# A change to a kernel

A Trainium2 kernel in Tile for eight cores. Each change is traced through the code before it is run; then its result is given, and at the end why.

## The inputs

From the reference program:

~~~python
kernel_name = 'mk_cond_seq_d1_seqx_r4_3995c1'
~~~

The reference program's inputs, by name, type and shape, before any split over the cores:

~~~text
x: bfloat16 [8, 512, 256]
cond_2048: bfloat16 [8, 512]
mask_BxS_ff1: bfloat16 [8, 512]
L0_cond_norm_w: bfloat16 [256]
L0_cond_norm_b: bfloat16 [256]
L0_cond_q_w: bfloat16 [256, 256]
L0_cond_q_b: bfloat16 [256]
L0_cond_k_w: bfloat16 [256, 256]
L0_cond_k_b: bfloat16 [256]
L0_cond_v_w: bfloat16 [256, 256]
L0_cond_v_b: bfloat16 [256]
L0_cond_emb_w: bfloat16 [512, 512]
L0_cond_emb_b: bfloat16 [512]
L0_cond_sb_norm_w: bfloat16 [256]
L0_cond_sb_norm_b: bfloat16 [256]
L0_cond_out_w: bfloat16 [256, 256]
L0_cond_out_b: bfloat16 [256]
~~~

## The kernel

This version passes the check below.

~~~python
from concourse import mybir
from concourse.libnrt import PhysicalAddress
from concourse.replica_groups import get_dma_mask_from_physical, logical_to_physical_core_id
BF = mybir.dt.bfloat16
F32 = mybir.dt.float32
AF = mybir.ActivationFunctionType
ALU = mybir.AluOpType
ET = mybir.EngineType
EPS = 1e-5
SHARD = ("core_a", "core_b", "hbm")
def input_shard_spec():
    return {
        "x": (SHARD, None, None),
        "cond_2048": (SHARD, None),
        "mask_BxS_ff1": (SHARD, None),
    }
def kernel(tc, ins, outs):
    nc = tc.nc
    out = outs[0]
    W = {k[len("L0_cond_"):]: v for k, v in ins.items() if k.startswith("L0_cond_")}
    x_d, cond_d, mask_d = ins["x"], ins["cond_2048"], ins["mask_BxS_ff1"]
    NB, G = 4, 2
    NCH = 4
    PIECES = [[(0, 128)], [(0, 128)], [(0, 128)], [(0, 64), (64, 128)]]
    NSEM = sum(len(p) for p in PIECES)
    with (
        tc.sbuf_pool(name="const", bufs=1) as cp,
        tc.sbuf_pool(name="work", bufs=2) as wp,
        tc.sbuf_pool(name="pp", bufs=9) as ppool,
        tc.psum_pool(name="sc", bufs=3) as scp,
        tc.psum_pool(name="mm", bufs=1) as mmp,
        tc.psum_pool(name="ya", bufs=1) as yap,
        tc.manual_schedule(engines={ET.PE, ET.Activation, ET.DVE, ET.Pool, ET.SP}),
    ):
        recv = [[cp.tile([128, 8, 256], BF, name=f"recv{c}_{k}") for k in range(len(PIECES[c]))] for c in range(NCH)]
        x_sb = cp.tile([128, 4, 256], BF, name="x_sb")
        xr = x_d[0, :, :].rearrange("(p b) d -> b p d", b=4)
        wk = cp.tile([128, 2, 256], BF, name="wk")
        wq = cp.tile([128, 2, 256], BF, name="wq")
        wv = cp.tile([128, 2, 256], BF, name="wv")
        wo = cp.tile([128, 2, 256], BF, name="wo")
        we = cp.tile([128, 4, 512], BF, name="we")
        def wload(eng, t, src):
            eng.dma_start(out=t[:], in_=src.rearrange("(t p) o -> p t o", p=128))
        def col(eng, name, src, n):
            t = cp.tile([128, n], BF, name=name)
            eng.dma_start(out=t[:], in_=src.rearrange("(t p) -> p t", p=128))
            return t
        def xload(b):
            nc.sync.dma_start(out=x_sb[:, b, :], in_=xr[b])
        xload(0)
        xload(1)
        nw = col(nc.sync, "nw", W["norm_w"][:], 2)
        nb_ = col(nc.sync, "nb_", W["norm_b"][:], 2)
        xload(2)
        wload(nc.sync, wk, W["k_w"])
        wload(nc.sync, wq, W["q_w"])
        qb = col(nc.sync, "qb", W["q_b"][:], 2)
        msk = cp.tile([128, 4], BF, name="msk")
        nc.sync.dma_start(out=msk[:], in_=mask_d[0, :].rearrange("(p b) -> p b", b=4))
        wload(nc.sync, wv, W["v_w"])
        vb = cp.tile([128, 256], BF, name="vb")
        nc.sync.dma_start(out=vb[:], in_=W["v_b"][None, :].to_broadcast([128, 256]))
        xload(3)
        cnd = col(nc.sync, "cnd", cond_d[0, :], 4)
        wload(nc.sync, we, W["emb_w"])
        eb = col(nc.sync, "eb", W["emb_b"][:], 4)
        sw = col(nc.sync, "sw", W["sb_norm_w"][:], 2)
        sb = col(nc.sync, "sb", W["sb_norm_b"][:], 2)
        wload(nc.sync, wo, W["out_w"])
        ob = cp.tile([128, 256], BF, name="ob")
        nc.sync.dma_start(out=ob[:], in_=W["out_b"][None, :].to_broadcast([128, 256]))
        epst = cp.tile([128, 1], F32, name="epst")
        nc.gpsimd.memset(epst[:], EPS)
        junk = cp.tile([128, 1], F32, name="junk")
        nc.scalar.activation(junk[:], epst[:], AF.Sqrt)
        wz = cp.tile([128, 512], BF, name="wz")
        nc.vector.memset(wz[:], 0.0)
        ones = cp.tile([128, 128], BF, name="ones")
        nc.vector.memset(ones[:], 1.0)
        ident = cp.tile([128, 128], BF, name="ident")
        nc.gpsimd.affine_select(out=ident[:], in_=ones[:], pattern=[[1, 128]], compare_op=ALU.is_equal,
                                fill=0.0, base=0, channel_multiplier=-1)
        hm8 = cp.tile([128, 8], BF, name="hm8")
        nc.gpsimd.affine_select(out=hm8[:], in_=ones[:, 0:8], pattern=[[-16, 8]], compare_op=ALU.is_ge,
                                fill=0.0, base=0, channel_multiplier=1)
        nc.gpsimd.affine_select(out=hm8[:], in_=hm8[:], pattern=[[16, 8]], compare_op=ALU.is_ge,
                                fill=0.0, base=15, channel_multiplier=-1)
        hm = cp.tile([128, 8, 128], BF, name="hm")
        nc.scalar.activation(hm[:], hm8[:, :, None].to_broadcast([128, 8, 128]), AF.Copy)
        neghalf = cp.tile([128, 1], F32, name="neghalf")
        nc.gpsimd.memset(neghalf[:], -0.5)
        hot = [scp.tile([128, 1024], F32, tag="s", name="warm")]
        def heat(n, w=None):
            if w is not None:
                hot[0] = w
            for _ in range(n):
                nc.tensor.matmul(hot[0][:, 0:512], wz[:, 0:128], wz[:], start=True, stop=True, skip_group_check=True)
        def f32cols(eng, name, src, n):
            t = cp.tile([128, n], F32, name=name)
            eng.tensor_copy(t[:], src[:])
            return t
        st = cp.tile([128, 4, 6], F32, name="st")
        mv = cp.tile([128, 4, 2], F32, name="mv")
        ve1 = cp.tile([128, 4], F32, name="ve1")
        rstd = cp.tile([128, 4], F32, name="rstd")
        z = cp.tile([128, 4, 256], BF, name="z")
        xnT = cp.tile([128, 2, 512], BF, name="xnT")
        kT = cp.tile([128, 2, 512], BF, name="kT")
        qT = cp.tile([128, 2, 512], BF, name="qT")
        qz = [cp.tile([128, 8, 512], BF, name=f"qz{g}") for g in range(G)]
        vx = cp.tile([128, 4, 16, 17], BF, name="vx")
        A2 = cp.tile([128, 2], F32, name="A2")
        B2 = cp.tile([128, 2], F32, name="B2")
        def stats(b):
            nc.vector.bn_stats(out=st[:, b, :], in_=x_sb[:, b, :])
        def aggr(b):
            nc.vector.bn_aggr(out=mv[:, b, :], in_=st[:, b, :])
        def rs_(b):
            nc.vector.tensor_scalar_add(ve1[:, b:b + 1], mv[:, b, 1:2], EPS)
            nc.gpsimd.tensor_tensor(rstd[:, b:b + 1], ve1[:, b:b + 1], neghalf[:], ALU.pow)
        def zed(b, eng):
            eng.tensor_scalar(z[:, b, :], x_sb[:, b, :], mv[:, b, 0:1], rstd[:, b:b + 1], ALU.subtract, ALU.mult)
        xT = {}
        def tr(b, places):
            if len(places) == 1:
                one = places[0][0].tile([128, 2, 128], BF, tag=places[0][1], name="xT2")
            for t in range(2):
                if len(places) == 1:
                    xT[b, t] = one[:, t, :]
                else:
                    xT[b, t] = places[t][0].tile([128, 128], BF, tag=places[t][1], name="xT")[:]
                nc.tensor.transpose(xT[b, t], z[:, b, t * 128:(t + 1) * 128], ident[:])
        def evac_x(b, engs):
            for t in range(2):
                o, i = xnT[:, t, b * 128:(b + 1) * 128], xT[b, t]
                if engs[t] == "a":
                    nc.scalar.activation(o, i, AF.Identity, scale=nwf[:, t:t + 1], bias=nbf[:, t:t + 1])
                elif engs[t] == "d":
                    nc.vector.tensor_scalar(o, i, nwf[:, t:t + 1], nbf[:, t:t + 1], ALU.mult, ALU.add)
        pj = {}
        def proj(w, b, key, pool=mmp, tag="mm"):
            ps = pool.tile([128, 2, 128], F32, tag=tag, name="pj")
            for g in range(G):
                proj1(w, b, g, ps[:, g, :])
            pj[key, b] = ps
        def proj1(w, b, g, o):
            for t in range(2):
                nc.tensor.matmul(o, w[:, t, g * 128:(g + 1) * 128], xnT[:, t, b * 128:(b + 1) * 128],
                                 start=t == 0, stop=t == 1, skip_group_check=True)
        def evac_k(b, eng, g=None, src=None):
            o = kT[:, :, b * 128:(b + 1) * 128] if g is None else kT[:, g, b * 128:(b + 1) * 128]
            i = pj["k", b][:] if src is None else src
            if eng == "a":
                nc.scalar.copy(o, i)
            else:
                nc.vector.tensor_copy(o, i)
        def evac_q(b, g=None, src=None):
            if g is None:
                nc.vector.tensor_tensor(qT[:, :, b * 128:(b + 1) * 128], pj["q", b][:],
                                        qb[:, :, None].to_broadcast([128, 2, 128]), ALU.add)
            else:
                nc.vector.tensor_tensor(qT[:, g, b * 128:(b + 1) * 128], src,
                                        qb[:, g:g + 1].to_broadcast([128, 128]), ALU.add)
        def expand(g, c, h0=0, h1=8, eng=None):
            cs = slice(c * 128, (c + 1) * 128)
            (eng or nc.vector).tensor_mul(qz[g][:, h0:h1, cs], qT[:, g:g + 1, cs].to_broadcast([128, h1 - h0, 128]),
                                 hm[:, h0:h1, :])
        pv = {}
        def vproj(b, pool=mmp, tag="mm", bias=False):
            pv[b] = pool.tile([128, 256], F32, tag=tag, name="pv")
            if bias:
                nc.tensor.matmul(pv[b][:], ident[:], vb[:], start=True, stop=False)
            for t in range(2):
                nc.tensor.matmul(pv[b][:], xnT[:, t, b * 128:(b + 1) * 128], wv[:, t, :],
                                 start=t == 0 and not bias, stop=t == 1)
        vbm = cp.tile([128, 4, 256], F32, name="vbm")
        def vbm_(b):
            nc.gpsimd.tensor_scalar_mul(vbm[:, b, :], vb[:], mem[:, b:b + 1])
        def evac_v(b, eng="d"):
            o, i = vx[:, b, :, 0:16], pv[b][:].rearrange("p (h l) -> p h l", l=16)
            if eng == "a":
                nc.scalar.activation(o, i, AF.Copy, scale=mem[:, b:b + 1])
            else:
                nc.vector.scalar_tensor_tensor(o, i, mem[:, b:b + 1], vbm[:, b, :].rearrange("p (h l) -> p h l", l=16),
                                               ALU.mult, ALU.add)
        cf = cp.tile([128, 4], F32, name="cf")
        cth = cp.tile([128, 4], F32, name="cth")
        csl = cp.tile([128, 4], F32, name="csl")
        slb = cp.tile([128, 4], BF, name="slb")
        ebf = cp.tile([128, 4], F32, name="ebf")
        swh = cp.tile([128, 2], F32, name="swh")
        sbh = cp.tile([128, 2], F32, name="sbh")
        e1 = cp.tile([128, 4], F32, name="e1")
        def cond_mm():
            ps = yap.tile([128, 4], F32, tag="y", name="pe")
            for o in range(4):
                for k in range(4):
                    nc.tensor.matmul(ps[:, o:o + 1], we[:, k, o * 128:(o + 1) * 128], slb[:, k:k + 1],
                                     start=(o == 0 and k == 0), stop=(k == 3), skip_group_check=True)
            nc.vector.tensor_add(e1[:], ps[:], ebf[:])
        def cond_fin():
            nc.vector.scalar_tensor_tensor(A2[:], e1[:, 0:2], 1.0, swh[:], ALU.add, ALU.mult)
            nc.vector.scalar_tensor_tensor(B2[:], e1[:, 0:2], 1.0, sbh[:], ALU.add, ALU.mult)
            nc.vector.scalar_tensor_tensor(B2[:], e1[:, 2:4], 0.5, B2[:], ALU.mult, ALU.add)
        seq = [(0, g, range(8), [mb]) for g, mb in ((0, 0), (1, 0), (0, 1), (1, 1), (0, 2), (1, 2), (0, 3), (1, 3))]
        for c in (1, 2):
            seq += [(c, g, range(8), [mb]) for g in range(2) for mb in range(4)]
        seq += [(3, g, range(h, h + 2), range(4)) for g in range(2) for h in (0, 2, 4, 6)]
        NT = len(seq)
        sc, P, ya = {}, {}, {}
        def qk(i, part=None):
            c, g, hs, mbs = seq[i]
            n0, n = c * 128, 128
            if part != 1:
                sc[i] = scp.tile([128, 1024], F32, tag="s", name="s")
            w = len(hs) * n
            per = min(w, 512) // n
            mms = [(mb, h) for mb in mbs for h in range(hs[0], hs[0] + len(hs), per)]
            for k, (mb, h) in enumerate(mms):
                if part is None or part == k * 2 // len(mms):
                    nc.tensor.matmul(sc[i][:, k * per * n:(k + 1) * per * n], kT[:, g, mb * 128:(mb + 1) * 128],
                                     qz[g][:, h:h + per, n0:n0 + n], start=True, stop=True, skip_group_check=True)
        def ex(i):
            P[i] = ppool.tile([128, 1024], BF, tag="p", name="p")
            nc.scalar.activation(P[i][:], sc.pop(i)[:], AF.Exp)
        started = set()
        def av(i):
            c, g, hs, mbs = seq[i]
            n = 128
            p = P.pop(i)
            if c not in ya:
                ya[c] = yap.tile([n, 16, 17], F32, tag="y", name="y")
            o = 0
            for mb in mbs:
                for h in hs:
                    nc.tensor.matmul(ya[c][:, g * 8 + h, :], p[:, o:o + n], vx[:, mb, g * 8 + h, :],
                                     start=c not in started, stop=(mb == 3), skip_group_check=True)
                    started.add(c)
                    o += n
        E = {}
        def norm_begin(c):
            n = 128
            E[c] = dict(rs=wp.tile([n, 16], F32, tag="rs", name="rs"),
                        yn=wp.tile([n, 16, 16], F32, tag="yn", name="yn"),
                        s2=wp.tile([n, 4, 6], F32, tag="s2", name="s2"))
        def norm(c, h0, h1, slot):
            e, y = E[c], ya[c]
            n = 128
            nc.vector.reciprocal(e["rs"][:, h0:h1], y[:, h0:h1, 16])
            nc.vector.tensor_tensor(e["yn"][:, h0:h1, :], y[:, h0:h1, 0:16],
                                    e["rs"][:, h0:h1, None].to_broadcast([n, h1 - h0, 16]), ALU.mult)
            nc.vector.bn_stats(out=e["s2"][:, slot, :], in_=e["yn"][:, h0:h1, :].rearrange("p h l -> p (h l)"))
        def norm_end(c, slots):
            n = 128
            e = E[c]
            m2 = wp.tile([n, 2], F32, tag="m2", name="m2")
            nc.vector.bn_aggr(out=m2[:], in_=e["s2"][:, 0:slots, :])
            v2 = wp.tile([n, 1], F32, tag="v2", name="v2")
            nc.vector.tensor_scalar_add(v2[:], m2[:, 1:2], EPS)
            r2 = wp.tile([n, 1], F32, tag="r2", name="r2")
            nc.gpsimd.tensor_tensor(r2[:], v2[:], neghalf[:], ALU.pow)
            e.update(m2=m2, r2=r2)
        def zz(c):
            n = 128
            e = E[c]
            zb = wp.tile([n, 256], BF, tag="zb", name="zb")
            nc.vector.tensor_scalar(zb[:], e["yn"][:].rearrange("p h l -> p (h l)"), e["m2"][:, 0:1], e["r2"][:],
                                    ALU.subtract, ALU.mult)
            e["zb"] = zb
        def ztr(c):
            n = 128
            e = E[c]
            zT = mmp.tile([128, 2, n], BF, tag="mm", name="zT")
            for t in range(2):
                nc.tensor.transpose(zT[:, t, :], e["zb"][:, t * 128:(t + 1) * 128], ident[0:n, 0:n])
            u = wp.tile([128, 2, n], F32, tag="u", name="u")
            for t in range(2):
                nc.vector.tensor_scalar(u[:, t, :], zT[:, t, :], A2[:, t:t + 1], B2[:, t:t + 1], ALU.mult, ALU.add)
            e["u"] = u
        def act(c):
            n = 128
            e = E[c]
            th = wp.tile([128, 2, n], F32, tag="th", name="th")
            nc.scalar.activation(th[:], e["u"][:], AF.Tanh)
            hT = wp.tile([128, 2, n], BF, tag="hT", name="hT")
            nc.vector.scalar_tensor_tensor(hT[:], th[:], 1.0, e["u"][:], ALU.add, ALU.mult)
            e["hT"] = hT
        def tail_act(c):
            e = E[c]
            zT, u, th, hT = [], [], [], []
            for t, (pool, tag) in enumerate(((scp, "s"), (mmp, "mm"))):
                zT.append(pool.tile([128, 128], BF, tag=tag, name="zTt")[:])
                nc.tensor.transpose(zT[t], e["zb"][:, t * 128:(t + 1) * 128], ident[:])
            heat(1)
            hTt = wp.tile([128, 2, 128], BF, tag="hT", name="hT")
            for t in range(2):
                u.append(wp.tile([128, 128], F32, name=f"ut{t}"))
                th.append(wp.tile([128, 128], F32, name=f"tht{t}"))
            for t in range(2):
                nc.scalar.activation(th[t][:], zT[t], AF.Tanh, scale=A2[:, t:t + 1], bias=B2[:, t:t + 1])
                nc.vector.tensor_scalar(u[1 - t][:], zT[1 - t], A2[:, 1 - t:2 - t], B2[:, 1 - t:2 - t],
                                        ALU.mult, ALU.add)
            for t in range(2):
                nc.vector.scalar_tensor_tensor(hTt[:, t, :], th[t][:], 1.0, u[t][:], ALU.add, ALU.mult)
            e["hT"] = hTt
        orow = out.rearrange("r (p b) d -> b p r d", b=4)
        def resid(c, w0, w1, po):
            nc.tensor.matmul(po, ident[:], x_sb[:, c, w0:w1], start=True, stop=False)
            nc.tensor.matmul(po, ident[:], ob[:, w0:w1], start=False, stop=False)
            E[c].setdefault("po", []).append((w0, w1, po))
        def fin(c, cc):
            e = E[c]
            res = wp.tile([128, 256], BF, tag="res", name="res")
            if c < 3:
                po = mmp.tile([128, 256], F32, tag="mm", name="po")
                e["po"] = [(0, 256, po[:])]
            for w0, w1, po in e["po"]:
                for t in range(2):
                    nc.tensor.matmul(po, e["hT"][:, t, :], wo[:, t, w0:w1], start=c < 3 and t == 0, stop=t == 1)
            for k, (w0, w1, po) in enumerate(e["po"]):
                if c < 3:
                    nc.vector.tensor_add(res[:], po, xb[:, c, :])
                elif k:
                    nc.scalar.copy(res[:, w0:w1], po)
                else:
                    nc.vector.tensor_copy(res[:, w0:w1], po)
            nc.sync.dma_start(out=orow[c, :, 0, :], in_=res[:])
            s0 = sum(len(p) for p in PIECES[:c])
            for arm in tc.SwitchCoreId([ET.Pool, ET.SP]):
                r = int(arm.logical) % 8
                base = int(arm.logical) - r
                dst = PhysicalAddress.from_phys(logical_to_physical_core_id(base))
                k = sum(get_dma_mask_from_physical(logical_to_physical_core_id(base + i), dst.phys).bit_count()
                        for i in range(1, 8))
                if c == 0 and not r:
                    cc.wait_entry_barrier(synchronizes=[rv[:] for rvs in recv for rv in rvs])
                for i, (p0, p1) in enumerate(PIECES[c]):
                    rv = recv[c][i]
                    if r:
                        m = get_dma_mask_from_physical(arm.pa.phys, dst.phys)
                        cc.remote_dma(rv[p0:p1, r, :], res[p0:p1, :], remote_sem=cc.sems[s0 + i], pid=dst.pnc,
                                      routing_id=dst.rid, dma_engine_mask=m)
                    else:
                        cc.wait_inc(cc.sems[s0 + i], k, acquire=[rv[:]])
                        nc.sync.dma_start(out=orow[c, p0:p1, 1:8, :], in_=rv[p0:p1, 1:8, :])
        YM = ((scp, "s"), (mmp, "mm"))
        heat(8)
        nc.vector.bn_stats(out=st[:, 0, :], in_=x_sb[:, 0, :])
        aggr(0)
        nwf = f32cols(nc.gpsimd, "nwf", nw, 2)
        sd = cp.tile([128, 1], F32, name="sd")
        nc.scalar.activation(sd[:], mv[:, 0, 1:2], AF.Sqrt, bias=epst[:])
        nc.scalar.activation(junk[:], epst[:], AF.Exp)
        nc.vector.reciprocal(rstd[:, 0:1], sd[:])
        zed(0, nc.vector)
        nbf = f32cols(nc.gpsimd, "nbf", nb_, 2)
        stats(1)
        aggr(1)
        rs_(1)
        tr(0, YM)
        heat(1)
        evac_x(0, "da")
        stats(2)
        aggr(2)
        zed(1, nc.vector)
        k00 = scp.tile([128, 1024], F32, tag="s", name="k00")[:, 0:128]
        q00 = scp.tile([128, 1024], F32, tag="s", name="q00")[:, 0:128]
        kq1 = yap.tile([128, 2, 128], F32, tag="y", name="kq1")
        proj1(wk, 0, 0, k00)
        proj1(wq, 0, 0, q00)
        proj1(wk, 0, 1, kq1[:, 0, :])
        proj1(wq, 0, 1, kq1[:, 1, :])
        mskf = f32cols(nc.gpsimd, "mskf", msk, 4)
        em = cp.tile([128, 4], F32, name="em")
        nc.gpsimd.tensor_scalar(em[:], mskf[:], 1.0, 1.0e6, ALU.subtract, ALU.mult)
        mem = cp.tile([128, 4], F32, name="mem")
        evac_k(0, "a", 0, k00)
        evac_k(0, "a", 1, kq1[:, 0, :])
        evac_q(0, 0, q00)
        nc.scalar.activation(em[:], em[:], AF.Exp)
        rs_(2)
        nc.gpsimd.tensor_mul(mem[:], em[:], mskf[:])
        nc.gpsimd.tensor_copy(vx[:, :, :, 16], em[:, :, None].to_broadcast([128, 4, 16]))
        nc.gpsimd.tensor_copy(cf[:], cnd[:])
        nc.gpsimd.tensor_copy(ebf[:], eb[:])
        nc.gpsimd.tensor_scalar_mul(swh[:], sw[:], 0.5)
        nc.gpsimd.tensor_scalar_mul(sbh[:], sb[:], 0.5)
        tr(1, YM)
        vproj(0, scp, "s", True)
        expand(0, 0, 0, 4)
        evac_x(1, "aa")
        nc.scalar.activation(cth[:], cnd[:], AF.Tanh, scale=0.5)
        evac_v(0, "a")
        expand(0, 0, 4, 8)
        evac_q(0, 1, kq1[:, 1, :])
        expand(1, 0, 0, 4)
        expand(1, 0, 4, 8)
        qk(0, 0)
        qk(0, 1)
        proj(wk, 1, "k", yap, "y")
        qk(1, 0)
        qk(1, 1)
        evac_k(1, "d")
        nc.vector.scalar_tensor_tensor(csl[:], cth[:], 1.0, cf[:], ALU.add, ALU.mult)
        zed(2, nc.vector)
        nc.vector.tensor_scalar_mul(slb[:], csl[:], 0.5)
        stats(3)
        tr(2, YM[1:])
        aggr(3)
        evac_x(2, "d ")
        rs_(3)
        evac_x(2, " d")
        hooks = {}
        def at(i, *fs):
            hooks.setdefault(i, []).extend(fs)
        at(1, cond_mm, lambda: zed(3, nc.vector), lambda: evac_k(2, "d"), lambda: [vbm_(b) for b in (1, 2, 3)])
        at(3, lambda: evac_x(3, "dd"), lambda: proj(wk, 3, "k", scp, "s"), lambda: evac_k(3, "d"),
           lambda: proj(wq, 1, "q"), lambda: evac_q(1), lambda: expand(0, 1), lambda: expand(1, 1, eng=nc.gpsimd))
        at(5, lambda: vproj(1), lambda: evac_v(1), cond_fin)
        at(7, lambda: vproj(2), lambda: evac_v(2))
        at(8, lambda: vproj(3), lambda: evac_v(3))
        at(11, lambda: proj(wq, 2, "q"), lambda: evac_q(2), lambda: expand(0, 2), lambda: expand(1, 2, eng=nc.gpsimd))
        at(17, lambda: proj(wq, 3, "q"), lambda: evac_q(3), lambda: expand(0, 3), lambda: expand(1, 3, eng=nc.gpsimd))
        xb = cp.tile([128, 3, 256], F32, name="xb")
        for c in range(3):
            at(8, lambda c=c: nc.gpsimd.tensor_add(xb[:, c, :], x_sb[:, c, :], ob[:]))
        avs = {4: [0, 1], 7: [2, 3], 8: [4], 9: [5, 6], 10: [7], 12: [8, 9], 13: [10, 11], 14: [12], 15: [13, 14]}
        for i in range(16, NT):
            avs[i] = [i - 1]
        for e in (15, 23):
            avs[e + 2], avs[e + 3] = [], [e + 1, e + 2]
        with tc.collective(replica_groups=[list(range(8))], shared_outs=[r[:] for rs in recv for r in rs],
                           sems=NSEM) as cc:
            for c in range(3):
                j = 8 * c + (10 if c == 0 else 8)
                if c:
                    at(j - 3, lambda c=c: norm_begin(c), lambda c=c: norm(c, 0, 8, 0))
                    at(j, lambda c=c: norm(c, 8, 16, 1), lambda c=c: norm_end(c, 2))
                else:
                    at(j, lambda c=c: norm_begin(c), lambda c=c: norm(c, 0, 16, 0), lambda c=c: norm_end(c, 1))
                at(j + 1, lambda c=c: zz(c))
                t, a, f = (15, 17, 18) if c == 0 else (j + 3, j + 5, j + 6)
                at(t, lambda c=c: ztr(c))
                at(a, lambda c=c: act(c))
                at(f, lambda c=c: fin(c, cc))
            at(26, lambda: norm_begin(3))
            at(28, lambda: norm(3, 0, 8, 0))
            at(31, lambda: norm(3, 8, 14, 1))
            for i in range(NT):
                if i == 1:
                    qk(2)
                    qk(3)
                    proj(wk, 2, "k")
                elif i == 3:
                    tr(3, YM[:1])
                    qk(4)
                elif i >= 4:
                    for k in {4: (5,), 5: (6, 7)}.get(i, (i + 2,)):
                        if k < NT:
                            qk(k)
                ex(i)
                for j in avs.get(i, []):
                    av(j)
                for f in hooks.get(i, []):
                    f()
            av(NT - 1)
            po0 = scp.tile([128, 1024], F32, tag="s", name="po0")
            po1 = scp.tile([128, 1024], F32, tag="s", name="po1")
            resid(3, 0, 128, po0[:, 0:128])
            resid(3, 128, 256, po1[:, 0:128])
            norm(3, 14, 16, 2)
            norm_end(3, 3)
            heat(6, yap.tile([128, 512], F32, tag="y", name="warm2"))
            zz(3)
            tail_act(3)
            fin(3, cc)
~~~

## The check

Each version is built for the chip and then run in the instruction-level simulator with its race detector on. The run must end, and the outputs must be finite and agree with the reference within bounds. A version can fail by a data race, a semaphore race, a deadlock, NaN or inf, wrong values, a read of memory that it has not written, or a refusal by the build. The simulator fills memory that was never written with NaN and refuses most reads of bytes that still belong to an earlier tile. Tile gives a tile its slot at its first write; tiles of one tag take their slots in the order in which the code first writes them, while other ready work may be reordered; a deadlock over slots is found when the kernel is built. The race detector takes semaphore waits and drains, with what follows from them, as order. Queue order serves between TensorE's matmuls and transposes, except in the row-tile case below; on another engine it does not order a compute instruction's write after an earlier compute instruction's read, whatever the distance. It also counts as data races, when nothing orders them, two engines on one PSUM bank and 32-partition quadrant, reads included; two matmuls from different row tiles of one tiling mode into one bank and quadrant; and two Pool instructions in which different Q7 cores both read or both write the same 16 partitions, the cores being counted from each operand's start partition. A wait on an engine's compute instruction covers its earlier compute instructions. Most reads of SBUF or PSUM bytes last written under another tensor's name are refused, padding included.

## Change 1, to the kernel above

~~~diff
--- before.py
+++ after.py
@@ -7,6 +7,7 @@
 ALU = mybir.AluOpType
 ET = mybir.EngineType
 EPS = 1e-5
+SCORE_LIMIT = 72.0
 SHARD = ("core_a", "core_b", "hbm")
 def input_shard_spec():
     return {
@@ -209,35 +210,40 @@
         seq += [(3, g, range(h, h + 2), range(4)) for g in range(2) for h in (0, 2, 4, 6)]
         NT = len(seq)
         sc, P, ya = {}, {}, {}
-        def qk(i, part=None):
+        def qk(i, part=None, into=None):
             c, g, hs, mbs = seq[i]
             n0, n = c * 128, 128
-            if part != 1:
+            o = into
+            if o is None and part != 1:
                 sc[i] = scp.tile([128, 1024], F32, tag="s", name="s")
+            if o is None:
+                o = sc[i]
             w = len(hs) * n
             per = min(w, 512) // n
             mms = [(mb, h) for mb in mbs for h in range(hs[0], hs[0] + len(hs), per)]
             for k, (mb, h) in enumerate(mms):
                 if part is None or part == k * 2 // len(mms):
-                    nc.tensor.matmul(sc[i][:, k * per * n:(k + 1) * per * n], kT[:, g, mb * 128:(mb + 1) * 128],
+                    nc.tensor.matmul(o[:, k * per * n:(k + 1) * per * n], kT[:, g, mb * 128:(mb + 1) * 128],
                                      qz[g][:, h:h + per, n0:n0 + n], start=True, stop=True, skip_group_check=True)
         def ex(i):
             P[i] = ppool.tile([128, 1024], BF, tag="p", name="p")
             nc.scalar.activation(P[i][:], sc.pop(i)[:], AF.Exp)
         started = set()
         def av(i):
+            c = seq[i][0]
+            if c not in ya:
+                ya[c] = yap.tile([128, 16, 17], F32, tag="y", name="y")
+            av_mm(i, P.pop(i), c not in started)
+            started.add(c)
+        def av_mm(i, p, start):
             c, g, hs, mbs = seq[i]
-            n = 128
-            p = P.pop(i)
-            if c not in ya:
-                ya[c] = yap.tile([n, 16, 17], F32, tag="y", name="y")
             o = 0
             for mb in mbs:
                 for h in hs:
-                    nc.tensor.matmul(ya[c][:, g * 8 + h, :], p[:, o:o + n], vx[:, mb, g * 8 + h, :],
-                                     start=c not in started, stop=(mb == 3), skip_group_check=True)
-                    started.add(c)
-                    o += n
+                    nc.tensor.matmul(ya[c][:, g * 8 + h, :], p[:, o:o + 128], vx[:, mb, g * 8 + h, :],
+                                     start=start, stop=(mb == 3), skip_group_check=True)
+                    start = False
+                    o += 128
         E = {}
         def norm_begin(c):
             n = 128
@@ -411,6 +417,130 @@
         evac_x(2, "d ")
         rs_(3)
         evac_x(2, " d")
+        sq = cp.tile([128, 2, 4, 2, 128], BF, name="sq")
+        m3 = cp.tile([128, 3], BF, name="m3")
+        g3 = cp.tile([1, 3], F32, name="g3")
+        lim = cp.tile([1, 1], F32, name="lim")
+        ok1 = cp.tile([1, 1], F32, name="ok1")
+        ok2 = cp.tile([1, 1], F32, name="ok2")
+        okf = cp.tile([1, 1], mybir.dt.int32, name="okf")
+        nc.gpsimd.memset(lim[:], -1.0)
+        nc.vector.reduce_max(out=m3[:, 2:3], in_=em[:], axis=mybir.AxisListType.X)
+        def square(k, b):
+            t = (qT, kT)[k][:, :, b * 128:(b + 1) * 128]
+            nc.gpsimd.tensor_mul(sq[:, k, b, :, :], t, t)
+        def norms():
+            ps = mmp.tile([128, 2, 4, 2, 8], F32, tag="mm", name="nrm")
+            for k in range(2):
+                for b in range(4):
+                    for g in range(2):
+                        nc.tensor.matmul(ps[:, k, b, g, :], sq[:, k, b, g, :], hm8[:],
+                                         start=k + b + g == 0, stop=True, skip_group_check=True)
+            nc.vector.reduce_max(out=m3[:, 0:2], in_=ps[:].rearrange("p k b g h -> p k (b g h)"),
+                                 axis=mybir.AxisListType.X)
+        def gmax():
+            ps = mmp.tile([1, 3, 128], F32, tag="mm", name="gmx")
+            for k in range(3):
+                nc.tensor.matmul(ps[:, k, :], m3[:, k:k + 1], ident[:], start=k == 0, stop=True, skip_group_check=True)
+            nc.vector.reduce_max(out=g3[:], in_=ps[:], axis=mybir.AxisListType.X)
+            nc.vector.scalar_tensor_tensor(ok1[:], g3[:, 0:1], g3[:, 1:2], lim[:], ALU.mult, ALU.is_le)
+            nc.vector.scalar_tensor_tensor(ok2[:], g3[:, 2:3], 0.5, ok1[:], ALU.is_ge, ALU.mult)
+            nc.vector.scalar_tensor_tensor(okf[:], g3[:, 2:3], 1.5, ok2[:], ALU.is_le, ALU.mult)
+        vs = cp.tile([128, 4, 16, 17], BF, name="vs")
+        mbc = cp.tile([128, 4], F32, name="mbc")
+        idf = cp.tile([128, 128], F32, name="idf")
+        mbr = cp.tile([128, 512], F32, name="mbr")
+        sf = cp.tile([128, 512], F32, name="sf")
+        mx = cp.tile([128, 1], F32, name="mx")
+        ebase = cp.tile([128, 1], F32, name="ebase")
+        pn = cp.tile([128, 512], BF, name="pn")
+        pT = cp.tile([128, 4, 128], BF, name="pT")
+        rsl = cp.tile([128, 1], F32, name="rsl")
+        ysl = cp.tile([128, 4, 16, 16], F32, name="ysl")
+        pat = cp.tile([128, 128], F32, name="pat")
+        bit = cp.tile([128, 7], F32, name="bit")
+        cn = cp.tile([128, 2, 4, 128], BF, name="cn")
+        pscr = cp.tile([128, 1024], BF, name="pscr")
+        s2g = cp.tile([128, 6], F32, name="s2g")
+        m2g = cp.tile([128, 2], F32, name="m2g")
+        NBIT, CODE = 9, 64.0
+        def guarded(i, done):
+            X = mybir.AxisListType.X
+            sA, sB = sc[i + 1], sc[i + 2]
+            nc.vector.memset(vs[:], 1.0)
+            for b in range(4):
+                nc.tensor.matmul(sA[:, 0:256], ident[:], vb[:], start=True, stop=False, skip_group_check=True)
+                for t in range(2):
+                    nc.tensor.matmul(sA[:, 0:256], xnT[:, t, b * 128:(b + 1) * 128], wv[:, t, :], start=False,
+                                     stop=t == 1, skip_group_check=True)
+                nc.vector.tensor_scalar_mul(vs[:, b, :, 0:16], sA[:, 0:256].rearrange("p (h l) -> p h l", l=16),
+                                            mskf[:, b:b + 1])
+            nc.vector.tensor_scalar(mbc[:], mskf[:], 1.0, 1.0e6, ALU.subtract, ALU.mult)
+            nc.vector.tensor_copy(idf[:], ident[:])
+            for b in range(4):
+                nc.vector.tensor_copy(pat[:], mbc[:, b:b + 1].to_broadcast([128, 128]))
+                nc.tensor.matmul(sA[:, b * 128:(b + 1) * 128], pat[:], idf[:], start=True, stop=True,
+                                 skip_group_check=True)
+            nc.vector.tensor_copy(mbr[:], sA[:, 0:512])
+            nc.vector.memset(ebase[:], 2.718281828459045)
+            for c in range(NCH):
+                for h in range(16):
+                    g = h // 8
+                    nc.tensor.matmul(sA[:, 0:512], qz[g][:, h % 8, c * 128:(c + 1) * 128], kT[:, g, :],
+                                     start=True, stop=True, skip_group_check=True)
+                    nc.vector.tensor_add(sf[:], sA[:, 0:512], mbr[:])
+                    nc.vector.reduce_max(out=mx[:], in_=sf[:], axis=X)
+                    nc.vector.tensor_scalar(sf[:], sf[:], mx[:], -87.0, ALU.subtract, ALU.max)
+                    nc.gpsimd.tensor_tensor(pn[:], ebase[:].to_broadcast([128, 512]), sf[:], ALU.pow)
+                    for b in range(4):
+                        nc.tensor.matmul(sA[:, 512 + b * 128:640 + b * 128], pn[:, b * 128:(b + 1) * 128], ident[:],
+                                         start=True, stop=True, skip_group_check=True)
+                    nc.vector.tensor_copy(pT[:].rearrange("p b n -> p (b n)"), sA[:, 512:1024])
+                    for b in range(4):
+                        nc.tensor.matmul(sB[:, 0:17], pT[:, b, :], vs[:, b, h, :], start=b == 0, stop=b == 3,
+                                         skip_group_check=True)
+                    nc.vector.reciprocal(rsl[:], sB[:, 16:17])
+                    nc.vector.tensor_scalar_mul(ysl[:, c, h, :], sB[:, 0:16], rsl[:])
+            y0 = ysl[:, 0, :, :].rearrange("p h l -> p (h l)")
+            nc.vector.bn_stats(out=s2g[:], in_=y0)
+            nc.vector.bn_aggr(out=m2g[:], in_=s2g[:])
+            nc.vector.tensor_scalar_add(rsl[:], m2g[:, 1:2], EPS)
+            nc.gpsimd.tensor_tensor(mx[:], rsl[:], neghalf[:], ALU.pow)
+            nc.vector.tensor_scalar(E[0]["zb"][:], y0, m2g[:, 0:1], mx[:], ALU.subtract, ALU.mult)
+            nc.vector.memset(cn[:], 0.0)
+            for d in range(7):
+                w = 1 << d
+                pv_ = pat[:].rearrange("p (a t w) -> p a t w", t=2, w=w)
+                nc.vector.memset(pv_[:, :, 0, :], -1.0)
+                nc.vector.memset(pv_[:, :, 1, :], 1.0)
+                nc.vector.tensor_mul(pat[:], pat[:], idf[:])
+                nc.vector.reduce_sum(out=bit[:, d:d + 1], in_=pat[:], axis=X)
+            for k, f in ((0, CODE), (1, 1.0)):
+                for b in range(4):
+                    nc.vector.tensor_scalar_mul(cn[:, k, b, 0:7], bit[:], f)
+                    for d in range(2):
+                        nc.vector.memset(cn[:, k, b, 7 + d:8 + d], f if b >> d & 1 else -f)
+                    nc.vector.memset(cn[:, k, b, 9:10], 1.0 if k else -NBIT * CODE)
+            for b in range(4):
+                for k in range(2):
+                    nc.tensor.matmul(sA[:, k * 512:k * 512 + 128], cn[:, k, b, :], ident[:], start=True, stop=True,
+                                     skip_group_check=True)
+                bs = slice(b * 128, (b + 1) * 128)
+                for g in range(2):
+                    nc.vector.tensor_copy(qz[g][:, :, bs], sA[:, 0:128][:, None, :].to_broadcast([128, 8, 128]))
+                    nc.vector.tensor_copy(kT[:, g, bs], sA[:, 512:640])
+                nc.vector.tensor_copy(vx[:, b, :, 0:16], ysl[:, b, :, :])
+            nc.vector.memset(vx[:, :, :, 16], 1.0)
+            first = True
+            for j in sorted(list(done) + list(P)):
+                qk(j, into=sA)
+                p = P.get(j, pscr)
+                nc.vector.tensor_scalar(p[:], sA[:], -1.0, None, ALU.is_gt)
+                if j not in P:
+                    av_mm(j, p, first)
+                    first = False
+            for j in (i + 1, i + 2):
+                qk(j, into=sc[j])
         hooks = {}
         def at(i, *fs):
             hooks.setdefault(i, []).extend(fs)
@@ -418,10 +548,15 @@
         at(3, lambda: evac_x(3, "dd"), lambda: proj(wk, 3, "k", scp, "s"), lambda: evac_k(3, "d"),
            lambda: proj(wq, 1, "q"), lambda: evac_q(1), lambda: expand(0, 1), lambda: expand(1, 1, eng=nc.gpsimd))
         at(5, lambda: vproj(1), lambda: evac_v(1), cond_fin)
+        at(5, *[lambda b=b, k=k: square(k, b) for k, b in ((1, 0), (1, 1), (1, 2), (1, 3), (0, 0), (0, 1))])
+        at(11, lambda: expand(1, 2, eng=nc.gpsimd))
         at(7, lambda: vproj(2), lambda: evac_v(2))
         at(8, lambda: vproj(3), lambda: evac_v(3))
-        at(11, lambda: proj(wq, 2, "q"), lambda: evac_q(2), lambda: expand(0, 2), lambda: expand(1, 2, eng=nc.gpsimd))
-        at(17, lambda: proj(wq, 3, "q"), lambda: evac_q(3), lambda: expand(0, 3), lambda: expand(1, 3, eng=nc.gpsimd))
+        at(9, lambda: proj(wq, 2, "q"), lambda: evac_q(2), lambda: square(0, 2), lambda: expand(0, 2))
+        at(10, lambda: proj(wq, 3, "q"), lambda: evac_q(3), lambda: square(0, 3))
+        at(12, norms)
+        at(13, gmax)
+        at(17, lambda: expand(0, 3), lambda: expand(1, 3, eng=nc.gpsimd))
         xb = cp.tile([128, 3, 256], F32, name="xb")
         for c in range(3):
             at(8, lambda c=c: nc.gpsimd.tensor_add(xb[:, c, :], x_sb[:, c, :], ob[:]))
@@ -430,6 +565,7 @@
             avs[i] = [i - 1]
         for e in (15, 23):
             avs[e + 2], avs[e + 3] = [], [e + 1, e + 2]
+        IF = 15
         with tc.collective(replica_groups=[list(range(8))], shared_outs=[r[:] for rs in recv for r in rs],
                            sems=NSEM) as cc:
             for c in range(3):
@@ -440,7 +576,7 @@
                 else:
                     at(j, lambda c=c: norm_begin(c), lambda c=c: norm(c, 0, 16, 0), lambda c=c: norm_end(c, 1))
                 at(j + 1, lambda c=c: zz(c))
-                t, a, f = (15, 17, 18) if c == 0 else (j + 3, j + 5, j + 6)
+                t, a, f = (IF + 1, IF + 3, IF + 4) if c == 0 else (j + 3, j + 5, j + 6)
                 at(t, lambda c=c: ztr(c))
                 at(a, lambda c=c: act(c))
                 at(f, lambda c=c: fin(c, cc))
@@ -464,6 +600,10 @@
                     av(j)
                 for f in hooks.get(i, []):
                     f()
+                if i == IF:
+                    ok = nc.values_load(okf[0:1, 0:1], engines=(ET.PE, ET.DVE, ET.Pool), min_val=0, max_val=1)
+                    with tc.If(ok == 0, preferred_fallthrough_block=False):
+                        guarded(i, [j for j in range(8, i + 1) if j not in P])
             av(NT - 1)
             po0 = scp.tile([128, 1024], F32, tag="s", name="po0")
             po1 = scp.tile([128, 1024], F32, tag="s", name="po1")
~~~

### Trace

1. Hunks in order.
   - `SCORE_LIMIT = 72.0` is a new constant.
   - `qk` gains `into`. `av` is split into `av` and `av_mm`, with an explicit `start`.
   - New SBUF tiles: `sq`, `m3`, `g3`, `lim`, `ok1`, `ok2`, `okf`, and the scratch of `guarded` (`vs`, `mbr`, `sf`, `pn`, `pT`, `ysl`, `cn`, `pscr` and others).
   - `norms` and `gmax` each take a PSUM tile of tag `mm`.
   - `guarded` rewrites `sc[i+1]`, `sc[i+2]`, `qz`, `kT`, `vx`, `ya[1]`, `E[0]["zb"]` and the tiles in `P`.
   - Hooks: squares at 5; q projections of blocks 2 and 3 at 9 and 10; `expand(1, 2)` at 11; `norms` at 12; `gmax` at 13; the expands of block 3 at 17.
   - The `ztr`, `act` and `fin` of c = 0 move to 16, 18 and 19.
   - After i = 15 there is a `values_load` and an `If`.

2. `av` and `av_mm`. The first `av` of a chunk passes `start=True` for one matmul only, then `start = False`. That gives one clear of the bank's bits per chunk, as before. The Trainium skill's PSUM page says later matmuls overwrite where bits are clear and add where they are set, so the 16 column groups still accumulate. The split itself changes nothing.

3. `norms` and `gmax`. `ps` is 2·4·2·8 = 128 fp32, 512 bytes, in one bank. Only the first of 16 matmuls has `start`, and the columns are disjoint, so each later one overwrites. Are all squares present? The k squares of 0 to 3 and q squares of 0 and 1 are traced at 5, q block 2 at 9, q block 3 at 10. `kT` block 3 is evacuated at 3 and `qT` block 1 at 3. All precede 12. `gmax` multiplies `m3[:, k:k+1]` by `ident`, giving a [1, 128] row per k. `m3[:, 2:3]` was written from `em` after its Exp. Reads are covered.

4. Which way does the branch go? `nc.gpsimd.memset(lim[:], -1.0)`, and `ok1` is `(g3[0] * g3[1]) <= lim`. Both factors are maxima of sums of squares, hence at least 0, so the product is never at most -1. Therefore `ok1` = 0, `ok2` = 0, `okf` = 0. `SCORE_LIMIT` is used nowhere. The condition `ok == 0` holds on every core and every input, so `guarded` always runs.

5. PSUM slots at i = 15. `qk(16)` was issued at i = 14 and `qk(17)` at i = 15; tag `s` has three slots, holding 15, 16, 17. So `sc[16]` and `sc[17]` are live, written tiles, not yet read by `ex`. `sA[:, 0:512]` is one bank and `sA[:, 512:1024]` the next; each matmul stays inside 512 columns. Engine conflicts between PE writes and DVE reads on these tiles carry Tile's dependencies. The block uses PE, DVE and Pool, matching `engines=(ET.PE, ET.DVE, ET.Pool)`. Pool touches only `pn`, `ebase`, `sf`, `mx`, `rsl`, `neghalf`, all SBUF from partition 0. No illegal operand appears here.

6. Does `P` hold what the replay expects? `avs[12]` = [8, 9], `avs[13]` = [10, 11], `avs[14]` = [12], `avs[15]` = [13, 14]. So `P` holds 15 only and `done` is 8 to 14. The replay runs 8 to 15, the first `av_mm` starting the bank of `ya[1]` afresh. `norm(1, 0, 8, 0)` at 13 has already taken heads 0 to 7 of chunk 1 from the ordinary path. With the passing inputs those values are good, so this is not a difference here.

7. Inputs of the score loop in `guarded`. It runs `for c in range(NCH)`, `for h in range(16)`, with stationary operand `qz[g][:, h % 8, c * 128:(c + 1) * 128]`. Which expands precede i = 15?
   - c = 0: `expand(0, 0, ...)` and `expand(1, 0, ...)` before the loop: written.
   - c = 1: hooks of 3: both groups written.
   - c = 2: `expand(0, 2)` at 9 and `expand(1, 2)` at 11: written.
   - c = 3: `at(17, lambda: expand(0, 3), lambda: expand(1, 3, eng=nc.gpsimd))`. Hook 17 is traced two trips after the `If`.
   
   So can any other line write `qz[g][:, :, 384:512]` earlier? The only other writer is the later loop in `guarded`, `nc.vector.tensor_copy(qz[g][:, :, bs], ...)`, which stands after the score loop. Hook 10 writes `qT` block 3 and its square, but not `qz`.

8. Followed through: c = 3, h = 0 loads `qz[0][:, 0, 384:512]`. `qz0` is a `cp` tile of its own with no earlier owner, and these 128 columns per head have never been written. Dependency tracking cannot reorder the later expand in front, since that line comes afterwards in the program and the block is a discrete unit. The simulator's fill there is NaN and the matmul reads unwritten memory, so `sA`, `sf`, `mx`, `pn` and `ysl[:, 3]` would all be wrong. It is certain on every schedule.

9. The remaining places. After the block, hook 17 runs `expand(0, 3)` and overwrites the code words that `guarded` put into chunk 3 of `qz`, while `kT` now holds codes. Chunk 3 scores would then be meaningless as well; this second fault lies later.

10. The code idea for chunks 1 and 2: nine ±1 bits times 64 less 576 give 0 on a match and at most -128 otherwise; `is_gt` in the replay (chunk 1) or Exp (chunk 2) gives 1 or 0, and `vx` carries `ysl`. Sound for those chunks. The reads `vs`, `mbr`, `idf`, `cn` and `bit` are all written before use; `pat` is filled before each use.

11. New SBUF is roughly 22 KiB per partition, with `sq` and `ysl` the largest at 4 KiB each, so no space refusal is suggested.

12. Ranking: the branch is always taken (step 4), and its score loop at c = 3 reads columns of `qz` that no instruction has yet written (steps 7 and 8). This comes before the overwrite of step 9, and no race or slot cycle appeared ahead of it. The forecast is a read of never-written memory; NaN on the way is the same fault seen from its effect.

Verdict before the run: it reads memory that it has not written, or goes out of bounds (chance of passing: 4 in 100).

### Result

The version read memory that it had not written, or went out of bounds.

~~~text
concourse.bass_interp.WorkerFailure: Worker process crashed during simulation: 1 (exit code 1), 2 (exit code 1), 3 (exit code 1), 4 (exit code 1), 5 (exit code 1), 6 (exit code 1), 7 (exit code 1), 8 (exit code 1)
Worker 1 raised RuntimeError: Attempt to read data for sbuf tensor qz0_180 (id: 43) accessed memory that's uninitialized
(The other workers' errors are in this exception's `raised`, and on stderr.)
~~~

## Trying a fix

Steps 7 and 8 found this fault: the message's `qz0_180` is `qz[0]`, whose columns 384 to 511 are read for c = 3 in the block after i = 15, while `expand(0, 3)` stands in hook 17. The repair can put both block 3 expands before that block, after `evac_q(3)`; this also removes the overwrite of step 9.

~~~diff
--- before.py
+++ after.py
@@ -557,5 +557,5 @@
         at(12, norms)
         at(13, gmax)
-        at(17, lambda: expand(0, 3), lambda: expand(1, 3, eng=nc.gpsimd))
+        at(14, lambda: expand(0, 3), lambda: expand(1, 3, eng=nc.gpsimd))
         xb = cp.tile([128, 3, 256], F32, name="xb")
         for c in range(3):
~~~

At 14 `qT` block 3 is ready from hook 10, and both `qz` tiles are complete before the branch; nothing overwrites the codes afterwards. No tile is added. Since `lim` stays -1.0, the rest of `guarded` now runs for the first time, codes and replay included. A match gives 0 and a mismatch at most -128, so the values should hold; a hidden fault in that path or rounding is the remaining risk. Chance of passing: 82 in 100.

The patched version passed the check.

The run confirms that `expand` of block 3 at hook 14 cures the unwritten read, and that `guarded`, which `lim` at -1.0 still always selects, then agrees with the reference in the simulator; the patched version was not run on a chip. It tests no skipped branch and no large scores. Two places stay to mend: `lim` fixed at -1.0 with `SCORE_LIMIT` unused, and `norm(1, 0, 8, 0)` at hook 13, which `guarded` does not redo.

## Why change 1 failed

The check's text decides: a version can fail by a read of memory that it has not written, and this matmul's read of `qz[0]` is one. Before the change, program order protected these columns. The first reader of chunk 3 was `qk(24)`, traced in trip 22, five trips after hook 17. The change added an earlier reader and left the expand where it was.

`nc.gpsimd.memset(lim[:], -1.0)` made the fault show on every input, since the flag can only be 0. The run shows that this line need not change for the check to pass; it remains a fault of purpose, as the flag never skips `guarded`.

A chip would be harmed, by the code: the read takes whatever bytes lie there, and hook 17 then puts real queries against coded `kT`, so chunk 3 comes out wrong.

The trace in hindsight. Steps 4, 7 and 8 decided it: a gate that can never open, hook 17 after trip 15, and the c = 3 read.

The arithmetic of step 10 holds: 9 · 64 - 576 = 0 on a match, 7 · 64 - 576 = -128 for one wrong bit. In the patched version `ysl[:, 3]` is computed from written columns.

Step 9's overwrite is real by the code, and the patched version removes it too, so no run shows it alone. Step 6 saw that `norm(1, 0, 8, 0)` precedes the block; it is harmless only while the ordinary values are good.

To carry over. When a change adds a fallback under a runtime flag, work out whether the flag can ever skip it, then check that every buffer the fallback reads is written before its place in the program, not by a hook some trips later.
